# A change to a kernel

A Trainium2 kernel in raw Bass. Each change is traced through the code before it is run; then its result is given, and at the end why.

## The inputs

From the reference program:

~~~python
kernel_name = 'mk_metaformer_d2_conv_nchw256_r2_0f2673'
~~~

The reference program's inputs, by name, type and shape:

~~~text
x: float32 [2, 128, 48, 48]
L0_conv_qkv_w: float32 [384]
L0_conv_qkv_b: float32 [384]
L0_conv_out_w: float32 [128, 128]
L0_conv_pos_table: float32 [225, 8]
L0_ffn_router_w: float32 [8, 128]
L0_ffn_w1: float32 [8, 128, 128]
L0_ffn_b1: float32 [8, 128]
L0_ffn_w2: float32 [8, 128, 128]
L0_ffn_b2: float32 [8, 128]
L1_conv_W1: float32 [1, 1, 9, 1, 1]
L1_conv_W2: float32 [32, 1, 9, 9]
L1_conv_conv1_w: float32 [32, 128]
L1_conv_conv1_b: float32 [32]
L1_conv_conv2_w: float32 [128, 32]
L1_conv_conv2_b: float32 [128]
L1_conv_gn1_g: float32 [32]
L1_conv_gn1_b: float32 [32]
L1_conv_gnm_g: float32 [32]
L1_conv_gnm_b: float32 [32]
L1_conv_gn2_g: float32 [128]
L1_conv_gn2_b: float32 [128]
L1_ffn_gate_w: float32 [128, 16]
L1_ffn_gate_b: float32 [16]
L1_ffn_w1: float32 [16, 128, 256]
L1_ffn_w2: float32 [16, 128, 256]
L1_ffn_w3: float32 [16, 256, 128]
~~~

## The kernel

This version passes the check below. Parts that the changes do not touch are left out, as marked.

~~~python
import concourse.bass as bass
from concourse import mybir
from contextlib import ExitStack
def metaformer_program(nc, x_tok, params, consts, pos_bias, out_wT, conv1_wT, conv2_wT, w2_rows, w1_conv,
                       router_wT, gate_wT, gate_b, moe0_w1, moe0_w2, moe0_b1, moe0_b2, moe1_w12, moe1_w3, out):
    fp32 = mybir.dt.float32
    i32 = mybir.dt.int32
    ALU = mybir.AluOpType
    ACT = mybir.ActivationFunctionType
    AX = mybir.AxisListType.X
    ds = bass.ds
    P = 128
    NB = 2
    IMG = 48
    NT = IMG * IMG
    TT = NT // P
    HEADS, HD, WS, WK = 8, 16, 4, 8
    NW = IMG // WS
    HW_ = NW // 2
    STEPS = 2 * NW
    Q = WS * WS
    KEYS = WK * WK
    GRID = NW + 1
    GROW = GRID * Q
    TG = 3
    NG = TT // TG
    EX = (8, 16)
    RING = 4
    GW = 1
    BITS = 4
    J = -(-((2 * NT + (P - 1) * EX[1]) // P) // RING) * RING
    WORDS = J // RING
    EMAX = max(EX)
    DG = TG * P
# ... lines 35 to 40 stand in the diff
    KX, KA = 9, 3
    names = {}
    ctx = ExitStack()
    with ctx:
        def sb(name, shape, dt=fp32):
            return ctx.enter_context(nc.sbuf_tensor(name, shape, dt))
        def S(name):
            if name not in names:
# ... lines 49 to 62 stand in the diff
        VT = [big[:, o + k * W:o + (k + 1) * W].rearrange("p (n c) -> p n c", c=P) for k in range(4)]
        o += 4 * W
        QBD = [big[:, o + k * W:o + (k + 1) * W].rearrange("p (w m) -> p w m", m=P // 2) for k in range(4)]
        W12 = big[:, 0:EX[1] * 512].rearrange("p (e h) -> p e h", h=512)
        W3 = sb("w3", [P, EX[1], 2, P])
        n = EX[0] * P
        moe0 = sb("moe0_or_conv1", [P, 2 * n])
        W1E, W2E = (moe0[:, k * n:(k + 1) * n].rearrange("p (e c) -> p e c", c=P) for k in range(2))
        B1C = sb("moe0_b1", [P, EX[0]])
        B2D = sb("moe0_b2", [ROWS, DG])
        CM = [sb(f"chan_major{b}", [P, NT]) for b in range(NB)]
        o = 2 * HALF
# ... lines 75 to 81 stand in the diff
        att2 = sb("att2_or_moe", [P, 14 * P])
        PTB = gath[:, 8 * W:12 * W]
# ... lines 84 to 90 stand in the diff
        o += 38 + 224
# ... lines 92 to 97 stand in the diff
        BIAS = sb("pos_bias", [P, KEYS])
        OWT = sb("out_w", [P, P])
        OWP = sb("out_w_parity", [P, 2, P])
# ... lines 101 to 107 left out
        GB = sb("gate_b", [P, EX[1]])
# ... lines 109 to 113 left out
        RT = sb("route", [P, 6, EMAX * TT])
        RS = sb("route_small", [P, 8, EMAX])
        RV = sb("route_rows", [P, 4, TT])
        RV4 = sb("route_packed", [P, J // RING])
        EJ = sb("expert_cmp", [P, EMAX * J // 2])
        EPK = [sb(f"experts_of_tiles{b}", [P, WORDS], i32) for b in range(NB)]
# ... lines 120 to 125 stand in the diff
            views = [att2[:, o + k * width:o + (k + 1) * width] for k in range(n)]
            o += n * width
            return views
        XTS, SG, HID = carve(2, P), carve(2, 256), carve(4, 256)
        W12S = [CM[0][:, k * 512:(k + 1) * 512].rearrange("p (a c) -> p a c", c=P) for k in range(RING)]
        XTS += [CM[0][:, RING * 512 + k * P:RING * 512 + (k + 1) * P] for k in range(2)]
        o = 0
        CMT = [a.rearrange("p (g n) -> p g n", n=P) for a in carve(NB, NG * P)]
# ... lines 134 to 143 stand in the diff
            return a[:, :].rearrange("p (r w h q) -> p r w h q", w=HW_, h=2, q=Q)[:, wy, :, hf, :]
        def attend(step, n):
            def at(k):
                b, s = divmod(n - k, STEPS)
                return (n - k, b, s // 2) if 0 <= b < NB else None
            step(n % 2, at)
# ... lines 150 to 156 left out
        def normed(*ln):
# ... lines 158 to 170 left out
        half, shared = DN // 2, NB * STEPS
        order = [("PRE",), *groups("ST", 0), ("LN", "LNA", 0), ("SQ", "LNA", 0), *groups("ST", 1)[:3], ("LV", "LNA", 0), *groups("LT", "LNA", 0),
                 *groups("ST", 1)[3:], ("LN", "LNA", 1)]
# ... lines 174 to 185 left out
            *every(2, 4, groups("AN", "LR", 0, 0)), (19, ("LG", 0, 1)), (20, ("RC", 0, 1, 0)), (21, ("RE", 0, 1)), *every(22, 1, choice(0, 1, 1, 6)),
# ... lines 187 to 190 left out
            *every(56, 2, groups("AN", "XL", 0)), (61, ("XC", 0)), (62, ("XCE", 0)), (62, ("GN", "XC", 0)), (65, ("GS", "XC", 0)), (67, ("GQ", "XC", 0)),
            (69, ("XCH", 0)), *every(71, 1, taps(0, 0, 54)), (89, ("GN", "XM", 0)), (91, ("GS", "XM", 0)), (93, ("GQ", "XM", 0)), (95, ("XMH", 0)),
            *every(96, 1, [("XU", 0, n) for n in range(4)])])
        order += [*normed("XL", 1), *[("XU", 0, n) for n in range(4, 8)], ("GN", "XU", 0), *groups("XG", 1), ("GS", "XU", 0), ("GQ", "XU", 0),
                  ("XC", 1), ("XCE", 1), ("GN", "XC", 1), ("GS", "XC", 1), ("GQ", "XC", 1), ("XCH", 1), *groups("XUH", 0),
                  *taps(1, 0, 9), *groups("XZ", 0), *groups("AN", "XL", 1), *taps(1, 9, 24), *routing(1, 0), *taps(1, 24, 54),
                  *choice(1, 0, 1, 6), ("GN", "XM", 1), ("GS", "XM", 1), ("RP", 0), ("GQ", "XM", 1), ("XMH", 1), ("RS", 0),
                  *[("XU", 1, n) for n in range(8)], ("GN", "XU", 1), ("GS", "XU", 1), ("GQ", "XU", 1), *groups("XUH", 1), *groups("XZ", 1),
# ... lines 199 to 217 left out
        def ln_wait(eng, *ph):
            k = on_act(*ph)
            eng.wait_ge(S("ln_done_act" if k else "ln_done_dve"), lt_of[k].index(ph) + 1)
        def ln_wait_all(eng, *ln):
            for k in (False, True):
                mine = [g for g in range(NG) if on_act(*ln, g) == k]
                if mine:
                    ln_wait(eng, *ln, mine[-1])
        def t_bank(n):
            return banks[t_banks[n]]
        def t_wait_full(eng, n):
            eng.wait_ge(S("t_full"), n + 1)
        def t_wait_read(eng, n):
            eng.wait_ge(S(f"t_read{t_banks[n]}"), t_turn[n] + 1)
        def t_wait_bank(eng, n):
            if t_turn[n]:
                eng.wait_ge(S(f"t_read{t_banks[n]}"), t_turn[n])
            if n >= behind_attention:
                eng.wait_ge(S("attn_y"), NB * NW)
        def t_wait_all_read(eng, *ph):
            last = [group_no[(*ph, g)] for g in range(NG)]
            for k in sorted({t_banks[n] for n in last}):
                t_wait_read(eng, max(n for n in last if t_banks[n] == k))
# ... lines 241 to 255 left out
        def gn_cols(ph):
            name, b = ph
# ... lines 258 to 268 stand in the diff
                    phases[name](*where)
        def tile_groups(eng, b, step, lag, experts=True):
            E = EX[1]
            words = EPK[b]
            held = eng.alloc_register(name=f"word_before_{eng.engine.name}{b}") if experts else None
            top = 2 ** (BITS * RING) - 1
            word = {}
            def group(q, h, w, first=False, last=False):
                word["before"] = eng.snap(held, min_val=0, max_val=top) if experts and not first else None
                def load():
                    if experts and not last:
                        word["now"] = eng.value_load(words[0:1, ds(w, 1)], min_val=0, max_val=top)
                for r in range(RING if not last else lag):
                    def expert(k):
                        slot = r - k
                        bits = word["now"] if slot >= 0 else word["before"]
                        shift = BITS * (slot % RING)
                        return (bits >> shift) & (E - 1) if shift else bits & (E - 1)
                    step(q * RING + r, r, h, expert, load)
                if experts and not last:
                    eng.reg_mov(held, word["now"])
            n = J // RING
            turns = (n - 2) // 2
            group(0, 0, 0, first=True)
            group(1, 1, 1)
            with eng.Fori(1, turns + 1) as turn:
                for h in range(2):
                    group(turn * 2 + h, h, turn * 2 + h)
            for q in range(2 * turns + 2, n):
                group(q, q % 2, q)
            group(n, n % 2, None, last=True)
        @block.sync
        def _(sp):
            for b in range(NB):
                sp.dma_start(XT[b][:, :, :], x_tok[b]).then_inc(S(f"x_in{b}"), 16)
                if b == 0:
                    sp.dma_start(CON[:, :], consts).then_inc(S("consts_in"), 16)
# ... lines 306 to 311 left out
            sp.dma_start(W1E[:, :, :], moe0_w1).then_inc(S("moe0_in"), 16)
            sp.dma_start(W2E[:, :, :], moe0_w2).then_inc(S("moe0_in"), 16)
            sp.dma_start(B1C[:, :], moe0_b1).then_inc(S("moe0_in"), 16)
            sp.dma_start(B2D[:, :], moe0_b2).then_inc(S("moe0_in"), 16)
            sp.dma_start(W3[:, :, :, :], moe1_w3).then_inc(S("moe1_in"), 16)
            def grid(b):
                return xv_dram[b].rearrange("(y x n) c -> y x n c", y=GRID, x=GRID)
# ... lines 319 to 325 stand in the diff
            def window_right(b):
                v = grid(b)
# ... lines 328 to 331 left out
            def window_bottom(b):
                sp.wait_ge(S(f"window_right{b}"), 16 * WS)
                rows = xv_dram[b].rearrange("(y x a f) c -> y x a (f c)", y=GRID, x=GRID, a=WS)
                sp.dma_start(rows[NW], rows[NW - 1][:, WS - 1:WS].broadcast_to([GRID, WS, WS * P])).then_inc(S(f"window_bottom{b}"), 16)
            def values(n):
# ... lines 337 to 344 left out
                for yb in range(2):
                    src = grid(b)[row + yb][hf:hf + NW].rearrange("(n w x) q c -> w (x q) n c", w=2, x=2)
                    for wl in range(2):
                        p0 = KEYS * wl + 2 * Q * yb
                        sp.dma_start(VT[n % 4][p0:p0 + 2 * Q], src[wl]).then_inc(S(f"v_in{n % 4}"), 16)
# ... lines 350 to 356 stand in the diff
                sp.dma_start(comb_dram[b][P:NG * ROWS, :], CMS[0:NG * ROWS - P, P:2 * P]).then_inc(S(f"comb_stored{b}"), 16)
                sp.wait_ge(S(f"comb_stored{b}"), 32)
                sp.dma_start(CMT[b][0:ROWS, :, :], comb_dram[b].rearrange("(g r) p -> r g p", r=ROWS)).then_inc(S(f"comb_rows{b}"), 16)
            def gates(k):
                b, q = divmod(k, 2 * NG)
                if k >= 3:
# ... lines 363 to 398 stand in the diff
                values(n)
                if n == 3:
# ... lines 401 to 408 left out
            sp.wait_ge(S("probs"), NB * STEPS)
            gates(0)
            sp.wait_ge(S("p_transposed"), NB * STEPS)
            gates(1)
            sp.wait_ge(S("weighed"), NB * STEPS)
            gates(2)
            sp.wait_ge(S("attn_y"), NB * NW)
            sp.wait_ge(S("scores"), NB * STEPS)
            for k in range(3, 4 * NG):
                gates(k)
                if k - 3 < EX[1] // 2:
                    e = 2 * (k - 3)
# ... lines 421 to 442 stand in the diff
                    nc.gpsimd.tensor_tensor(TOEP[:, a * KX:(a + 1) * KX, 32 * r:32 * r + 32], I32.unsqueeze(1).broadcast_to([P, KX, 32]),
                                            W2R[:, 4 * a - r + 3, :].unsqueeze(2).broadcast_to([P, KX, 32]), ALU.mult)
            nc.gpsimd.tensor_scalar(BAND[:, :], DJ[:, 0:32], W1C[:, 1:2], None, ALU.mult).then_inc(S("band"), 1)
            for j in range(1, 7):
                nc.gpsimd.tensor_scalar(BND[:, :], DJ[:, 32 * j:32 * j + 32], W1C[:, j + 1:j + 2], None, ALU.mult).then_inc(S("band"), 1)
                pool.wait_ge(S("band"), 2 * j)
                nc.gpsimd.tensor_tensor(BAND[:, :], BAND[:, :], BND[:, :], ALU.add).then_inc(S("band"), 1)
                pool.wait_ge(S("band"), 2 * j + 1)
            for r in range(4):
                blk = TOEP[32 * r:32 * r + 32, KX + KX // 2, 32 * r:32 * r + 32]
                nc.gpsimd.tensor_tensor(blk, blk, BAND[32 * r:32 * r + 32, :], ALU.add).then_inc(S("toeplitz"), 1)
                pool.wait_ge(S("toeplitz"), r + 1)
            def queries(n, b, row):
                if n % STEPS == 0:
                    pool.wait_ge(S("q_ready"), NG * (b + 1))
# ... lines 458 to 460 left out
                nc.gpsimd.tensor_tensor(out_, of_step(QY[b], row, n % 2).unsqueeze(2).broadcast_to([P, HW_, HEADS // 2, Q]),
                                        HM.unsqueeze(1).unsqueeze(3).broadcast_to([P, HW_, HEADS // 2, Q]),
                                        ALU.mult).then_inc(S("qbd"), 1)
            def shift(n):
# ... lines 465 to 467 left out
                nc.gpsimd.tensor_tensor(sb_, sb_, MXS[:, hf, :].unsqueeze(2).broadcast_to([P, HW_, KEYS]), ALU.subtract).then_inc(S("shifted"), 1)
            def norm(n):
# ... lines 470 to 475 left out
                nc.gpsimd.tensor_tensor(pn, pe_, RRC[:, hf, :].unsqueeze(2).broadcast_to([P, HW_, KEYS]), ALU.mult).then_inc(S("probs"), 1)
            def att(hf, at):
# ... lines 478 to 486 left out
            def add_normed(*ph):
                *ln, g = ph
                b, tiles = ln[-1], slice(g * TG, (g + 1) * TG)
                ln_wait(pool, *ph)
                nc.gpsimd.tensor_tensor(XT[b][:, tiles, :], XT[b][:, tiles, :], TN[b][:, tiles, :], ALU.add).then_inc(S(f"normed_added{b}"), 1)
            def dense(n):
                if n < DN:
# ... lines 494 to 497 left out
                    nc.gpsimd.tensor_tensor(HB[n % DRING], HB[n % DRING], GB_[k % 3][:, n % 4, :], ALU.mult).then_inc(S("gated"), 1)
            def pad(b):
                if b == 1:
                    pool.wait_ge(S("y_used"), DN)
# ... lines 502 to 525 stand in the diff
                hf = n % 2
                if n % STEPS == 0:
                    t_wait_all_read(pe, "LNA", b)
# ... lines 529 to 567 left out
            def att(hf, at):
# ... lines 569 to 597 left out
            def dense(n):
# ... lines 599 to 630 left out
            def route_b(b):
                E = EX[1]
# ... lines 633 to 635 left out
            def moe(b):
                if b == 0:
                    pe.wait_ge(S("moe1_in"), 16 * (1 + EX[1] // 2))
                    for k in range(NB):
                        t_wait_all_read(pe, "RT", 1, k)
                pe.wait_ge(S(f"experts{b}"), 1)
                def tx(j, r, h):
                    if r == 0:
                        pe.wait_ge(S(f"xs_in{h}"), (j - RING * h) * (16 // (2 * RING)) + 16 * (1 + b * through_buffer(h)))
                    if not isinstance(j, int) or b or j >= 2:
                        pe.wait_ge(S("xt_out"), j - 1 + b * J)
                    nc.tensor.transpose(banks[r % 2][:, 0:P], XS[h * RING + r], IDN).then_inc(S("x_transposed"), 1)
                def hid(j, r):
                    pe.wait_ge(S("xt_out"), j + 1 + b * J)
                    pe.wait_ge(S("w12_copied"), j + 1 + b * J)
                    if not isinstance(j, int) or b or j >= 2:
                        pe.wait_ge(S("hid1"), j - 1 + b * J)
                    for a in range(4):
                        ins = nc.tensor.matmul(banks[2 + r % 2][:, a * P:(a + 1) * P], W12S[r][:, a, :], XTS[r][:, :], start=True, stop=True)
                    ins.then_inc(S("h_full1"), 1)
                def ym(j, r, e):
                    if isinstance(j, int) and j == 0 and b == 0:
                        pe.wait_ge(S("routed1"), 1)
                    pe.wait_ge(S("hid1"), j + 1 + b * J)
                    if not isinstance(j, int) or b or j >= 2:
                        pe.wait_ge(S("y_ready"), j - 1 + b * J)
                    for a in range(2):
                        ins = nc.tensor.matmul(banks[6 + r % 2][:, 0:P], HID[r][:, a * P:(a + 1) * P], W3[:, ds(e, 1), a, :],
                                               start=(a == 0), stop=(a == 1))
                    ins.then_inc(S("y_full1"), 1)
                def step(j, r, h, expert, load):
                    ok = lambda k: not isinstance(j, int) or 0 <= j - k < J
                    if ok(0):
                        tx(j, r, h)
                    if ok(2):
                        hid(j - 2, (r + 2) % RING)
                    if r == 0:
                        load()
                    if ok(4):
                        ym(j - 4, r, expert(4))
                tile_groups(pe, b, step, 4)
# ... lines 677 to 682 left out
            def conv1(b):
# ... lines 684 to 709 left out
            def conv2(b, n):
# ... lines 711 to 723 left out
            run(LNA=lambda *w: normed_group(pe, "LNA", *w), A=lambda n: attend(att, n), YA=attended, RT=lambda *w: normed_group(pe, "RT", *w), LG=logits, RX=comb_rows,
                D=dense, RP=route_b, M=moe, XG=lambda *w: normed_group(pe, "XG", *w), XC=conv1, XT=taps, GS=group_stats, XU=conv2, XZ=conv_sum)
        @block.scalar
        def _(act):
# ... lines 728 to 743 left out
            def evac(dst, *ph):
                n, g = group_no[ph], ph[-1]
                t_wait_full(act, n)
                t_read(nc.scalar.activation(dst[:, g * TG * P:(g + 1) * TG * P], t_bank(n)[:, 0:TG * P], ACT.Copy), n)
# ... lines 748 to 773 left out
            def o_out(n, b, row):
# ... lines 775 to 778 left out
                nc.scalar.activation(OS[row % 2][:, :, hf].rearrange("p a w q -> p w a q"), banks[6 + hf][:, 0:192].rearrange("p (w a q) -> p w a q", a=2, q=Q),
                                     ACT.Identity, bias=VB, scale=VW).then_inc(S("o_out"), 1)
            def y_out(b, row):
                act.wait_ge(S("projected"), row + 1 + b * NW)
                nc.scalar.activation(QY[b][:, :].rearrange("p (r w h q) -> p r w h q", w=HW_, h=2, q=Q)[:, row].rearrange("p w h q -> p h w q"),
                                     banks[1][:, 0:NW * Q].rearrange("p (h w q) -> p h w q", h=2, q=Q), ACT.Copy).then_inc(S("attn_y"), 1)
            def att(hf, at):
# ... lines 786 to 793 left out
            def logit_exp(l, b):
# ... lines 795 to 798 left out
                nc.scalar.activation(RT[:, 1, 0:TT * EX[l]], RT[:, 0, 0:TT * EX[l]], ACT.Exp).then_inc(S("logit_exp"), 1)
            def dense(n):
                if n < DN:
                    act.wait_ge(S("h_full"), n + 1)
                    if n >= DRING:
                        act.wait_ge(S("y_used"), n - DRING + 1)
                    e = n % EX[0]
                    nc.scalar.activation(HB[n % DRING], banks[HBANK[n % 2]][:, 0:DG], ACT.Gelu, bias=B1C[:, e:e + 1]).then_inc(S("gelu"), 1)
            def moe(b):
                def xt(j, r):
                    act.wait_ge(S("x_transposed"), j + 1 + b * J)
                    if not isinstance(j, int) or b or j >= RING:
                        act.wait_ge(S("h_full1"), j + 1 - RING + b * J)
                    nc.scalar.activation(XTS[r][:, :], banks[r % 2][:, 0:P], ACT.Copy).then_inc(S("xt_out"), 1)
                def nonlin(j, r):
                    act.wait_ge(S("h_full1"), j + 1 + b * J)
# ... lines 815 to 833 stand in the diff
                nc.scalar.activation(gv[:, 6:7], gv[:, 5:6], ACT.Sqrt).then_inc(S("gn_std"), 1)
            def gn_coef(name, b):
                act.wait_ge(S("gn_coef"), gns.index((name, b)) + 1)
                return {"bias": GVB[b][:, 8:9], "scale": GVB[b][:, 7:8]}
            def conv1(b):
                act.wait_ge(S("conv1"), b + 1)
                if b == 1:
                    act.wait_ge(S("y_used"), DN)
                for hh in range(2):
                    nc.scalar.activation(HC[b][:, hh, :], banks[C1[b][hh]][:, 0:HALF], ACT.Identity, bias=C1B).then_inc(S("hc_ready"), 1)
            def conv_padded(b):
# ... lines 845 to 850 left out
            def conv_mid(b):
# ... lines 852 to 855 left out
            def conv2(b, n):
# ... lines 857 to 859 left out
                nc.scalar.activation(cm[:, hh * NW * NW // 2:(hh + 1) * NW * NW // 2, r, :],
                                     banks[UP[b][n % len(UP[b])]][:, 0:HALF].rearrange("p (n x) -> p n x", x=WS),
                                     ACT.Identity, bias=C2B).then_inc(S("up_out"), 1)
            def conv_out(b, g):
                norm = gn_coef("XU", b)
                cols = slice(g * DG, (g + 1) * DG)
                nc.scalar.activation(QY[b][:, cols], CM[b][:, cols], ACT.Relu, **norm).then_inc(S("z3_ready"), 1)
            def route_a(l, b, g):
                if l == 1:
                    act.wait_ge(S("z3_ready"), (b + 1) * NG)
# ... lines 870 to 876 stand in the diff
            def link(ins):
                chain[0] += 1
                ins.then_inc(S("dve_chain"), 1)
                dve.wait_ge(S("dve_chain"), chain[0])
            tt, ts = nc.vector.tensor_tensor, nc.vector.tensor_scalar
# ... lines 882 to 886 left out
            def layer_norm(*ph):
# ... lines 888 to 898 left out
                ts(lv[:, 3, :], lv[:, 3, :], 1.0 / P, eps, ALU.mult, ALU.add).then_inc(S("ln_var"), 1)
            def coefficients(*ph):
# ... lines 901 to 903 left out
                nc.vector.scalar_tensor_tensor(lv[:, 6, :], lv[:, 0, :], -1.0, lv[:, 5, :], ALU.mult, ALU.mult).then_inc(S("ln_coef"), 1)
# ... lines 905 to 912 left out
            def prepare():
                dve.wait_ge(S("consts_in"), 64)
                ts(QS[:, 0:1], QW, HD ** -0.5, None, ALU.mult)
                ts(QS[:, 1:2], QB, HD ** -0.5, None, ALU.mult).then_inc(S("q_scaled"), 1)
# ... lines 917 to 929 left out
            def edges(k):
# ... lines 931 to 933 left out
                rows = KG[k].rearrange("p y (x a e) -> p y a x e", a=WS, e=WS)
# ... lines 935 to 953 left out
            def att(hf, at):
# ... lines 955 to 958 left out
            def add_group(m, b, g):
                t_wait_full(dve, m)
                xt = XT[b][:, g * TG:(g + 1) * TG, :]
# ... lines 962 to 967 left out
            def route_views(l):
                E = EX[l]
                return (lambda k: RT[:, k, 0:TT * E].rearrange("p (t e) -> p t e", e=E), [RV[:, k, :] for k in range(4)],
                        lambda v: v.unsqueeze(2).broadcast_to([P, TT, E]), lambda v: v.unsqueeze(1).broadcast_to([P, TT, E]))
            def choose(l, b, piece):
# ... lines 973 to 975 left out
                if piece == 0:
# ... lines 977 to 982 left out
                    else:
# ... lines 984 to 986 left out
                        tt(row(0), row(0), over_e(v[0]), ALU.subtract).then_inc(S("logit_shift"), 1)
# ... lines 988 to 992 left out
                if piece in (2, 3):
# ... lines 994 to 999 left out
                    if k == 0:
                        link(nc.vector.scalar_tensor_tensor(row(1), row(2), -2.0, row(1), ALU.mult, ALU.add))
                if piece == 4:
                    if l:
                        tt(row(5), row(2), row(3), ALU.add).then_inc(S("chosen"), 1)
                    link(tt(v[2], v[0], v[1], ALU.add))
# ... lines 1006 to 1015 stand in the diff
                    parts = [RT[:, k, 0:c].rearrange("p (g t e) -> p g t e", e=E, t=TG) for k in range(2)]
                    tt(COMB[:, :, :, :].rearrange("p g e t -> p g t e"), parts[0], parts[1], ALU.add).then_inc(S("comb_set"), 1)
            def comb_rows(b):
# ... lines 1019 to 1025 left out
            def dense(n):
                if n >= DLAG and (n - DLAG) % EX[0] == EX[0] - 1:
                    added((n - DLAG) // EX[0])
            def added(gg):
                b, g = divmod(gg, NG)
                dve.wait_ge(S(f"normed_added{b}"), g + 1)
                dve.wait_ge(S("y_used"), EX[0] * (gg + 1))
                xt = XT[b][:, g * TG:(g + 1) * TG, :]
                tt(xt, xt, banks[YBANK[gg % 2]][:, 0:DG].rearrange("p (t c) -> p t c", c=P), ALU.add).then_inc(S("y_read"), 1)
# ... lines 1035 to 1040 left out
            def slots(b):
# ... lines 1042 to 1080 left out
                nc.vector.tensor_copy(EPK[b][:, :], RV4[:, 0:WORDS]).then_inc(S(f"experts{b}"), 1)
            def moe(b):
                def weights(j, r, e):
                    if not isinstance(j, int) or b or j >= RING:
                        dve.wait_ge(S("h_full1"), j + 1 - RING + b * J)
                    nc.vector.tensor_copy(W12S[r].rearrange("p a c -> p (a c)"),
                                          W12[:, ds(e, 1), :].rearrange("p a c -> p (a c)")).then_inc(S("w12_copied"), 1)
                def first(j, r):
                    dve.wait_ge(S("silu"), j + 1 + b * J)
# ... lines 1090 to 1101 stand in the diff
                    dve.wait_ge(S("moe1_in"), 16 * (1 + EX[1] // 2))
                dve.wait_ge(S(f"experts{b}"), 1)
# ... lines 1104 to 1118 stand in the diff
                    ins = nc.vector.bn_stats(GST[:, k, :], a)
                link(ins)
                link(nc.vector.bn_aggr(gv[:, 2:4], GST[:, 0:len(chunks), :]))
                ts(gv[:, 0:1], gv[:, 2:3], 1.0, None, ALU.mult)
                link(tt(gv[:, 4:5], gv[:, 2:3], gv[:, 2:3], ALU.mult))
                tt(gv[:, 1:2], gv[:, 4:5], gv[:, 3:4], ALU.add).then_inc(S("gn_in"), 1)
# ... lines 1125 to 1129 left out
                ts(gv[:, 5:6], gv[:, 5:6], 1e-5, None, ALU.add).then_inc(S("gn_var"), 1)
# ... lines 1131 to 1134 left out
                tt(gv[:, 8:9], beta, gv[:, 10:11], ALU.subtract).then_inc(S("gn_coef"), 1)
            def conv1(b):
                dve.wait_ge(S("hc_ready"), 2 * (b + 1))
                gn(("XC", b), [HC[b][:, hh, :] for hh in range(2)], N1G, N1B)
            def conv_mid(b):
                dve.wait_ge(S("conv2"), b + 1)
                dve.wait_ge(S("hp_ready"), b + 1)
                gn(("XM", b), [banks[TAP[b][hh]][:, 0:HALF] for hh in range(2)], NMG, NMB)
            def conv2(b):
# ... lines 1144 to 1146 left out
            def conv_sum(b, g):
                if g == 0:
                    dve.wait_ge(S(f"normed_added{b}"), 2 * NG)
                add_group(group_no[("XZ", b, g)], b, g)
                t_wait_read(dve, group_no[("XZ", b, g)])
# ... lines 1152 to 1156 left out
def constants():
    import numpy as np
    P, E, J, TT = 128, 16, 52, 18
    p = np.arange(P)
    j = np.arange(7)[:, None, None] + 1
    d = ((p[None, :, None] % 32) - np.arange(32)[None, None, :] + 4 == j)
    cols = [np.eye(P), p[:, None] < p[None, :], np.ones((P, P)),
            ((p[:, None] % 32) // 2 == (p[None, :] % 32) // 2) / 8.0, (p[:, None] // 8 == p[None, :] // 8) / 8.0,
# ... lines 1165 to 1171 stand in the diff
    import concourse.bacc as _bacc
    from concourse import mybir as _mybir
    from concourse.bass_utils import run_bass_kernel_spmd as _run
    a = {k: np.asarray(v) for k, v in inputs.items()}
    P = 128
# ... lines 1177 to 1186 left out
    w2_rows = np.zeros((4, 32, 12, 9), np.float32)
    for r in range(4):
        for m in range(12):
            if 0 <= m - 3 + r < 9:
                w2_rows[r, :, m] = w2[:, m - 3 + r]
    b2_rows = np.zeros((8, 3, 3, P), np.float32)
    for t in range(3):
        b2_rows[:, t, t] = a["L0_ffn_b2"]
    bc = lambda v: np.broadcast_to(v, (P,) + v.shape)
    arrays = {
        "x_tok": x, "params": params, "consts": constants(), "pos_bias": pos_bias,
        "out_wT": a["L0_conv_out_w"].T, "conv1_wT": a["L1_conv_conv1_w"].T, "conv2_wT": np.tile(a["L1_conv_conv2_w"].T, (4, 1)),
        "w2_rows": w2_rows.reshape(P, 12, 9), "w1_conv": bc(a["L1_conv_W1"].reshape(9)),
        "router_wT": a["L0_ffn_router_w"].T, "gate_wT": a["L1_ffn_gate_w"], "gate_b": bc(a["L1_ffn_gate_b"]),
        "moe0_w1": a["L0_ffn_w1"].transpose(1, 0, 2), "moe0_w2": a["L0_ffn_w2"].transpose(1, 0, 2),
        "moe0_b1": a["L0_ffn_b1"].T, "moe0_b2": b2_rows.reshape(24, 3 * P),
        "moe1_w12": np.concatenate([a["L1_ffn_w1"], a["L1_ffn_w2"]], axis=2).transpose(1, 0, 2),
        "moe1_w3": a["L1_ffn_w3"].reshape(16, 2, P, P).transpose(2, 0, 1, 3),
    }
    nc = _bacc.Bacc("TRN2", target_bir_lowering=False, num_devices=1)
    args = []
    for name in arrays:
        arrays[name] = np.ascontiguousarray(arrays[name])
        args.append(nc.dram_tensor("in_" + name, arrays[name].shape, _mybir.dt.from_np(arrays[name].dtype), kind="ExternalInput").ap())
    args.append(nc.dram_tensor("out", (2, P, 18, P), _mybir.dt.float32, kind="ExternalOutput").ap())
# ... lines 1212 to 1215 left out
~~~

## The check

Each version is built for the chip and then run in the instruction-level simulator with its race detector on. The run must end, and the outputs must be finite and agree with the reference within bounds. A version can fail by a data race, a semaphore race, a deadlock, NaN or inf, wrong values, a read of memory that it has not written, or a refusal by the build. The simulator fills memory that was never written with NaN and refuses most reads of bytes that still belong to an earlier tile.

## Change 1, to the kernel above

~~~diff
--- before.py
+++ after.py
@@ -35,6 +35,8 @@
     DN = NB * NG * EX[0]
     DLAG, DRING = 4, 5
     ROWS = EX[0] * TG
+    XR = P + 2
+    YRING = 2 * TT // RING
     C4 = 32
     CB, CX = NW + 2, IMG + 8
     HALF = NT // 4 // 2
@@ -49,14 +51,15 @@
                 names[name] = ctx.enter_context(nc.semaphore(name))
             return names[name]
         banks = [ctx.enter_context(nc.psum_tensor(f"bank{i}", [P, 512], fp32)) for i in range(8)]
-        xs_dram = [nc.dram_tensor(f"sorted_x{b}", (J * P, P), fp32).ap() for b in range(NB)]
-        ys_dram = [nc.dram_tensor(f"sorted_y{b}", (J * P, P), fp32).ap() for b in range(NB)]
+        xs_dram = [nc.dram_tensor(f"sorted_x{b}", (J * P, XR), fp32).ap() for b in range(NB)]
+        yt_dram = [nc.dram_tensor(f"returned{b}", (2 * NT + P, P), fp32).ap() for b in range(NB)]
         xv_dram = [nc.dram_tensor(f"windows{b}", (GRID * GROW, P), fp32).ap() for b in range(NB)]
         comb_dram = [nc.dram_tensor(f"combine{b}", (NG * ROWS, P), fp32).ap() for b in range(NB)]
         XT = [sb(f"residual{b}", [P, TT, P]) for b in range(NB)]
-        TN = [sb(f"normed{b}", [P, TT, P]) for b in range(NB)]
+        TNR = [sb(f"normed{b}", [P, TT, XR]) for b in range(NB)]
+        TN = [a[:, :, 0:P] for a in TNR]
         QY = [sb(f"qy{b}", [P, NT]) for b in range(NB)]
-        big = sb("padded_or_w12", [P, EX[1] * 512 + 4 * RING * P])
+        big = sb("padded_or_w12", [P, EX[1] * 512 + DRING * DG])
         KG = [big[:, b * GRID * GROW:(b + 1) * GRID * GROW].rearrange("p (y n) -> p y n", n=GROW) for b in range(NB)]
         W = HW_ * KEYS
         o = NB * GRID * GROW
@@ -75,7 +78,7 @@
         HC = [sb("conv_mid", [P, 2, HALF]), moe0[:, 0:o].rearrange("p (h n) -> p h n", n=HALF)]
         HP = [sb("conv_padded", [P, CB, CX]), moe0[:, o:o + CB * CX].rearrange("p (a x) -> p a x", x=CX)]
         gath = sb("gathered_or_att", [P, 2 * TT * P])
-        G = [gath[:, k * TT * P:(k + 1) * TT * P].rearrange("p (t c) -> p t c", c=P) for k in range(2)]
+        YR = [gath[:, k * P:(k + 1) * P] for k in range(YRING * RING)]
         GB_ = [gath[:, k * 4 * DG:(k + 1) * 4 * DG].rearrange("p (e n) -> p e n", n=DG) for k in range(3)]
         SB_, PE_ = ([gath[:, (2 * k + h) * W:(2 * k + h + 1) * W] for h in range(2)] for k in range(2))
         PN_ = [gath[:, (4 + k) * W:(5 + k) * W] for k in range(4)]
@@ -84,7 +87,7 @@
         PTS = [PTB[:, 2 * h * W:2 * (h + 1) * W].rearrange("p (n w m) -> p n w m", w=2, m=P) for h in range(2)]
         OS = [att2[:, (2 + h) * W:(3 + h) * W].rearrange("p (a h w q) -> p a h w q", a=2, h=2, q=Q) for h in range(2)]
         TOEP = sb("toeplitz", [P, KA * KX, P])
-        CON = sb("consts", [P, 5 * P + HEADS // 2 + 2 + 32 + 7 * 32 + EMAX + J + TT + RING])
+        CON = sb("consts", [P, 5 * P + HEADS // 2 + 2 + 32 + 7 * 32 + EMAX + J + TT + RING + TT + RING])
         IDN, TRI, ONE, G2, G8 = (CON[:, k * P:(k + 1) * P] for k in range(5))
         o = 5 * P
         HM, PAR, I32, DJ = CON[:, o:o + 4], CON[:, o + 4:o + 6], CON[:, o + 6:o + 38], CON[:, o + 38:o + 38 + 224]
@@ -92,6 +95,7 @@
         REV, JI, T128 = CON[:, o:o + EMAX], CON[:, o + EMAX:o + EMAX + J], CON[:, o + EMAX + J:o + EMAX + J + TT]
         o += EMAX + J + TT
         POW = CON[:, o:o + RING]
+        HOME, TRASH = CON[:, o + RING:o + RING + TT], CON[:, o + RING + TT:o + 2 * RING + TT]
         PRM = sb("params", [P, 16])
         (QW, QB, KW, KB, VW, VB, C1B, N1G, N1B, NMG, NMB, C2B, N2G, N2B) = (PRM[:, k:k + 1] for k in range(14))
         QS = sb("q_scaled", [P, 2])
@@ -120,6 +124,9 @@
         COMB = sb("combine", [P, NG, EX[0], TG])
         POS = [sb(f"slot{b}", [P, 2, TT], i32) for b in range(NB)]
         GATE = [sb(f"gate{b}", [P, 2, TT]) for b in range(NB)]
+        NEXT = [sb(f"second_tail{b}", [P, TT, 2]) for b in range(NB)]
+        HOMES = [sb(f"home_of_slot{b}", [P, J], i32) for b in range(NB)]
+        GSLOT = [sb(f"gate_of_slot{b}", [P, J]) for b in range(NB)]
         o = 0
         def carve(n, width):
             nonlocal o
@@ -134,10 +141,11 @@
         CMS = carve(1, 2 * P)[0]
         o = EX[1] * 512
         HB = [big[:, o + k * DG:o + (k + 1) * DG] for k in range(DRING)]
-        XG, YG = ([big[:, o + (2 * k + h) * RING * P:o + (2 * k + h + 1) * RING * P].rearrange("p (r c) -> p r c", c=P)
-                   for h in range(2)] for k in range(2))
-        XS, YS = ([g[h][:, r, :] for h in range(2) for r in range(RING)] for g in (XG, YG))
-        ZER = sb("zeros", [P, 512])
+        XG = [big[:, o + h * RING * XR:o + (h + 1) * RING * XR].rearrange("p (r c) -> p r c", c=XR) for h in range(2)]
+        XS = [XG[h][:, r, 0:P] for h in range(2) for r in range(RING)]
+        YL = [[a[:, k * 6 * P:(k + 1) * 6 * P] for a in pair for k in range(NG // 2)]
+              for pair in (QY, [t[:, :, :].rearrange("p t c -> p (t c)") for t in TNR])]
+        ZER = sb("pad_rows", [P, RING, XR])
         GST = sb("gn_stats", [P, 6, 6])
         GVB = [sb(f"gn_values{b}", [P, 12]) for b in range(NB)]
         def of_step(a, wy, hf):
@@ -258,11 +266,12 @@
             return banks[{"XC": C1, "XM": TAP, "XU": UP}[name][b][0]][:, DG:DG + 2]
         def through_buffer(h):
             return (J // RING + 1 - h) // 2
-        def ys_free(eng, b, j, r, h):
-            if r == 0 and (not isinstance(j, int) or b or j // RING >= 2):
-                eng.wait_ge(S(f"ys_out{h}"), (j - RING * h) * (16 // (2 * RING)) + 16 * b * through_buffer(h))
-        def gather_part(t):
-            return t // TG if t < TT - 1 else NG
+        def ring_turn(b, q):
+            return divmod(b * (J // RING) + q, YRING)
+        def y_rows_out(eng, b):
+            last = b * (J // RING) + J // RING - 1
+            for k in range(YRING):
+                eng.wait_ge(S(f"y_sent{k}"), 16 * RING * ((last - k) // YRING + 1))
         def run(**phases):
             for name, *where in order:
                 if name in phases:
@@ -319,7 +328,7 @@
             def windows_out(b):
                 ln_wait_all(sp, "LNA", b)
                 two = grid(b)[0:NW].rearrange("(g two) x n c -> two g x n c", two=2)
-                tn = TN[b][:, :, :].rearrange("p (g k) c -> p k g c", k=TG)
+                tn = TN[b].rearrange("p (g k) c -> p k g c", k=TG)
                 for k, half, x0, p0, p1 in ((0, 0, 0, 0, P), (1, 0, 8, 0, P // 2), (1, 1, 0, P // 2, P), (2, 1, 4, 0, P)):
                     dst = two[half][:, x0:x0 + (p1 - p0) // Q].rearrange("g x n c -> (x n) g c")
                     sp.dma_start(dst, tn[p0:p1, k]).then_inc(S(f"window_rows{b}"), 16)
@@ -350,7 +359,7 @@
             def zero_fill(b):
                 v = xs_dram[b].rearrange("(n r p) c -> n p r c", p=P, r=RING)
                 for n in range(J // RING):
-                    sp.dma_start(v[n], ZER[:, :].rearrange("p (r c) -> p r c", c=P)).then_inc(S(f"sorted_zero{b}"), 16)
+                    sp.dma_start(v[n], ZER[:, :, :]).then_inc(S(f"sorted_zero{b}"), 16)
             def combine_rows(b):
                 t_wait_read(sp, group_no[("RX", b)])
                 sp.dma_start(comb_dram[b][0:P, :], CMS[:, 0:P]).then_inc(S(f"comb_stored{b}"), 16)
@@ -363,36 +372,21 @@
                     sp.wait_ge(S("gated"), 4 * (k - 2))
                 rows = comb_dram[b][q * 4 * TG:(q + 1) * 4 * TG, :].rearrange("r p -> (r p)")
                 sp.dma_start(GB_[k % 3].rearrange("p e n -> p (e n)"), rows.unsqueeze(0).broadcast_to([P, 4 * DG])).then_inc(S(f"gates{k % 3}"), 16)
-            def moe(b):
-                n = J // RING
-                ys = ys_dram[b].rearrange("(q r p) c -> q p r c", p=P, r=RING)
-                def load(q, h, b=b):
-                    xs = xs_dram[b].rearrange("(q r p) c -> q p r c", p=P, r=RING)
-                    if not isinstance(q, int) or q >= 2:
-                        sp.wait_ge(S("x_transposed"), RING * (q - 1) + b * J)
-                    elif b:
-                        sp.wait_ge(S("x_transposed"), b * J)
-                    sp.dma_start(XG[h], xs[ds(q, 1)].rearrange("o p r c -> p (o r) c")).then_inc(S(f"xs_in{h}"), 16)
-                def store(q, h):
-                    sp.wait_ge(S("y_ready"), RING * (q + 1) + b * J)
-                    sp.dma_start(ys[ds(q, 1)].rearrange("o p r c -> p (o r) c"), YG[h]).then_inc(S(f"ys_out{h}"), 16)
-                def load_first(b):
-                    sp.wait_ge(S(f"scattered{b}"), 16 * 2 * TT)
-                    for q in range(2):
-                        load(q, q, b)
-                if b == 0:
-                    load_first(0)
-                turns = (n - 2) // 2
-                with sp.Fori(0, turns) as turn:
-                    for h in range(2):
-                        load(turn * 2 + (2 + h), h)
-                        store(turn * 2 + h, h)
-                for q in range(2 * turns, n):
-                    if q + 2 < n:
-                        load(q + 2, q % 2)
-                    elif q == n - 1 and b == 0:
-                        load_first(1)
-                    store(q, q % 2)
+            def sorted_rows(b, q):
+                xs = xs_dram[b].rearrange("(q r p) c -> q p r c", p=P, r=RING)
+                if q == 0:
+                    sp.wait_ge(S(f"scattered{b}"), 16 * TT)
+                if q >= 2 or b:
+                    sp.wait_ge(S("x_transposed"), RING * max(q - 1, 0) + b * J)
+                    sp.wait_ge(S("tails_read"), max(q - 1, 0) + b * (J // RING))
+                sp.dma_start(XG[q % 2], xs[q]).then_inc(S(f"xs_in{q % 2}"), 16)
+            def returned_rows(b):
+                y_rows_out(sp, b)
+                for k in range(NB if b == 0 else 0):
+                    t_wait_all_read(sp, "XZ", k)
+                rows = yt_dram[b][0:2 * NT, :].rearrange("(p g n) c -> g p (n c)", g=NG, n=2 * TG)
+                for g in range(NG):
+                    sp.dma_start(YL[b][g], rows[g]).then_inc(S(f"y_back{g}"), 16)
             windows_out(0)
             window_right(0)
             for n in range(NB * STEPS):
@@ -421,22 +415,27 @@
                     sp.dma_start(W12[:, e:e + 2], moe1_w12[:, e:e + 2]).then_inc(S("moe1_in"), 16)
                 if k == 2 * NG - 1:
                     combine_rows(1)
-            sp.wait_ge(S("zeros_set"), 1)
+            sp.wait_ge(S("zeros_set"), 2)
             for b in range(NB):
                 zero_fill(b)
-            moe(0)
-            moe(1)
-            for b in range(NB):
-                for g in range(NG):
-                    sp.wait_ge(S("out_ready"), b * NG + g + 1)
-                    sp.dma_start(out[b, :, g * TG:(g + 1) * TG, :], XT[b][:, g * TG:(g + 1) * TG, :]).then_inc(S("out_stored"), 16)
+            for q in range(J // RING):
+                sorted_rows(0, q)
+            for q in range(J // RING):
+                sorted_rows(1, q)
+            returned_rows(0)
+            returned_rows(1)
             sp.wait_ge(S("out_stored"), 16 * NB * NG)
         @block.gpsimd
         def _(pool):
-            nc.gpsimd.memset(ZER[:, :], 0.0).then_inc(S("zeros_set"), 1)
+            nc.gpsimd.memset(ZER[:, :, :], 0.0).then_inc(S("zeros_set"), 1)
             nc.gpsimd.memset(HP[0][:, :, :], 0.0).then_inc(S("pad_zero"), 1)
             nc.gpsimd.memset(PTB, 0.0).then_inc(S("pt_zero"), 1)
             pool.wait_ge(S("consts_in"), 64)
+            pool.wait_ge(S("zeros_set"), 1)
+            nc.gpsimd.tensor_scalar(ZER[:, :, P], TRASH, 1.0, None, ALU.mult).then_inc(S("zeros_set"), 1)
+            for b in range(NB):
+                nc.gpsimd.tensor_scalar(TNR[b][:, :, P], HOME, 1.0, None, ALU.mult).then_inc(S("homes_set"), 1)
+                nc.gpsimd.tensor_scalar(NEXT[b][:, :, 0], HOME, float(TG), None, ALU.add).then_inc(S("homes_set"), 1)
             pool.wait_ge(S("small_in"), 16 * 7)
             for a in range(KA):
                 for r in range(4):
@@ -502,24 +501,31 @@
                     nc.gpsimd.memset(HP[1][:, :, :], 0.0).then_inc(S("pad_zero"), 1)
             def scatter(b):
                 pool.wait_ge(S(f"routed{b}"), 1)
+                pool.wait_ge(S("first_gates"), b + 1)
+                pool.wait_ge(S("homes_set"), 2 * NB)
                 pool.wait_ge(S(f"sorted_zero{b}"), 16 * (J // RING))
+                half = TT // 2
+                def rows(k, t, done):
+                    nc.gpsimd.indirect_dma_start(xs_dram[b], bass.IndirectOffsetOnAxis(ap=POS[b][:, k, t:t + 1], axis=0),
+                                                 TNR[b][:, t, :], None).then_inc(S(done), 16)
                 for t in range(TT):
-                    for k in range(2):
-                        nc.gpsimd.indirect_dma_start(xs_dram[b], bass.IndirectOffsetOnAxis(ap=POS[b][:, k, t:t + 1], axis=0),
-                                                     TN[b][:, t, :], None).then_inc(S(f"scattered{b}"), 16)
-            def gather(b):
+                    rows(0, t, f"first_sent{b}{t // half}")
                 for h in range(2):
-                    pool.wait_ge(S(f"ys_out{h}"), 16 * (b + 1) * through_buffer(h))
-                if b == 0:
-                    pool.wait_ge(S("gated"), DN)
-                for t in range(TT):
-                    if b and t % TG == 0:
-                        pool.wait_ge(S("out_ready"), t // TG + 1)
-                    for k in range(2):
-                        nc.gpsimd.indirect_dma_start(G[k][:, t, :], None, ys_dram[b],
-                                                     bass.IndirectOffsetOnAxis(ap=POS[b][:, k, t:t + 1], axis=0)
-                                                     ).then_inc(S(f"gathered{gather_part(t)}"), 16)
-            run(A=lambda n: attend(att, n), AN=add_normed, D=dense, XC=pad, RS=scatter, F=gather)
+                    part = slice(h * half, (h + 1) * half)
+                    pool.wait_ge(S(f"first_sent{b}{h}"), 16 * half)
+                    nc.gpsimd.tensor_scalar(TNR[b][:, part, P:XR], NEXT[b][:, part, :], 1.0, None, ALU.mult).then_inc(S("second_tails"), 1)
+                    pool.wait_ge(S("second_tails"), 2 * b + h + 1)
+                    for t in range(h * half, (h + 1) * half):
+                        rows(1, t, f"scattered{b}")
+            def send_back(b):
+                for j in range(J):
+                    k = ring_turn(b, j // RING)[1]
+                    if j % RING == 0:
+                        pool.wait_ge(S("tails_read"), b * (J // RING) + j // RING + 1)
+                    pool.wait_ge(S("y_ready"), b * J + j + 1)
+                    nc.gpsimd.indirect_dma_start(yt_dram[b], bass.IndirectOffsetOnAxis(ap=HOMES[b][:, j:j + 1], axis=0),
+                                                 YR[k * RING + j % RING], None).then_inc(S(f"y_sent{k}"), 16)
+            run(A=lambda n: attend(att, n), AN=add_normed, D=dense, XC=pad, RS=scatter, M=send_back)
         @block.tensor
         def _(pe):
             def scores(n, b, row):
@@ -815,19 +821,27 @@
                     if not isinstance(j, int) or b or j >= 2:
                         act.wait_ge(S("hid1"), j - 1 + b * J)
                     nc.scalar.activation(SG[r % 2][:, :], banks[2 + r % 2][:, 0:256], ACT.Silu).then_inc(S("silu"), 1)
-                def tail(j, r, h):
+                def tail(j, r):
+                    turn, k = ring_turn(b, j // RING)
                     act.wait_ge(S("y_full1"), j + 1 + b * J)
-                    ys_free(act, b, j, r, h)
-                    nc.scalar.activation(YS[h * RING + r], banks[6 + r % 2][:, 0:P], ACT.Copy).then_inc(S("y_ready"), 1)
-                def step(j, r, h, expert, load):
-                    ok = lambda k: not isinstance(j, int) or 0 <= j - k < J
-                    if ok(0):
-                        xt(j, r)
-                    if ok(2):
-                        nonlin(j - 2, (r + 2) % RING)
-                    if ok(4):
-                        tail(j - 4, r, 1 - h)
-                tile_groups(act, b, step, 4, experts=False)
+                    if r == 0:
+                        act.wait_ge(S("tails_read"), b * (J // RING) + j // RING + 1)
+                        if turn:
+                            act.wait_ge(S(f"y_sent{k}"), 16 * RING * turn)
+                    nc.scalar.activation(YR[k * RING + r], banks[6 + r % 2][:, 0:P], ACT.Identity, scale=GSLOT[b][:, j:j + 1]).then_inc(S("y_ready"), 1)
+                if b == 0:
+                    act.wait_ge(S("gated"), DN)
+                for j in range(J + 4):
+                    if j < J:
+                        xt(j, j % RING)
+                    if 0 <= j - 2 < J:
+                        nonlin(j - 2, (j - 2) % RING)
+                    if j >= 4:
+                        tail(j - 4, j % RING)
+            def store(b):
+                for g in range(NG):
+                    act.wait_ge(S("out_ready"), b * NG + g + 1)
+                    nc.scalar.dma_start(out[b, :, g * TG:(g + 1) * TG, :], XT[b][:, g * TG:(g + 1) * TG, :]).then_inc(S("out_stored"), 16)
             def gn_sqrt(name, b):
                 gv, n = GVB[b], gns.index((name, b))
                 act.wait_ge(S("gn_var"), n + 1)
@@ -870,7 +884,7 @@
                 evac(CM[b], "RT", l, b, g)
             act.wait_ge(S("consts_in"), 64)
             run(SQ=sqrt_of, LT=normalize, LNA=lna, A=lambda n: attend(att, n), RT=route_a, RE=logit_exp, D=dense, M=moe,
-                XG=lambda b, g: evac(QY[b], "XG", b, g), XCE=conv1, GQ=gn_sqrt, XCH=conv_padded, XMH=conv_mid, XU=conv2, XUH=conv_out)
+                XG=lambda b, g: evac(QY[b], "XG", b, g), XCE=conv1, GQ=gn_sqrt, XCH=conv_padded, XMH=conv_mid, XU=conv2, XUH=conv_out, F=store)
         @block.vector
         def _(dve):
             chain = [0]
@@ -1006,10 +1020,13 @@
                     if l == 0:
                         link(nc.vector.tensor_scalar_max(v[2], v[2], 1e-12))
                     link(nc.vector.reciprocal(v[3], v[2]))
-                    tt(GATE[b][:, 0, :], v[0], v[3], ALU.mult)
-                    ins = tt(GATE[b][:, 1, :], v[1], v[3], ALU.mult)
                     if l == 0:
-                        link(ins)
+                        tt(GATE[b][:, 0, :], v[0], v[3], ALU.mult)
+                        link(tt(GATE[b][:, 1, :], v[1], v[3], ALU.mult))
+                    else:
+                        dve.wait_ge(S("homes_set"), 2 * NB)
+                        tt(TNR[b][:, :, P + 1], v[0], v[3], ALU.mult)
+                        tt(NEXT[b][:, :, 1], v[1], v[3], ALU.mult).then_inc(S("first_gates"), 1)
                 if piece == 5 and l == 0:
                     tt(row(0), row(2), over_e(GATE[b][:, 0, :]), ALU.mult)
                     link(tt(row(1), row(3), over_e(GATE[b][:, 1, :]), ALU.mult))
@@ -1090,12 +1107,18 @@
                     if not isinstance(j, int) or b or j >= RING:
                         dve.wait_ge(S("y_full1"), j + 1 - RING + b * J)
                     tt(HID[r][:, :], SG[r % 2][:, :], banks[2 + r % 2][:, 256:512], ALU.mult).then_inc(S("hid1"), 1)
+                def tails(j, h):
+                    dve.wait_ge(S(f"xs_in{h}"), (j - RING * h) * (16 // (2 * RING)) + 16 * (1 + b * through_buffer(h)))
+                    nc.vector.tensor_copy(HOMES[b][:, ds(j, RING)], XG[h][:, :, P])
+                    nc.vector.tensor_copy(GSLOT[b][:, ds(j, RING)], XG[h][:, :, P + 1]).then_inc(S("tails_read"), 1)
                 def step(j, r, h, expert, load):
                     ok = lambda k: not isinstance(j, int) or 0 <= j - k < J
                     if r == 0:
                         load()
                     if ok(0):
                         weights(j, r, expert(0))
+                        if r == RING - 1:
+                            tails(j - r, h)
                     if ok(2):
                         first(j - 2, (r + 2) % RING)
                 if b == 0:
@@ -1104,15 +1127,10 @@
                 tile_groups(dve, b, step, 4)
             def combine(b):
                 for g in range(NG):
-                    for part in range(g, g + (2 if g == NG - 1 else 1)):
-                        tiles = [t for t in range(g * TG, (g + 1) * TG) if gather_part(t) == part]
-                        dve.wait_ge(S(f"gathered{part}"), 16 * 2 * len(tiles) * (b + 1))
-                        for k in range(2):
-                            for t in tiles:
-                                ins = nc.vector.scalar_tensor_tensor(XT[b][:, t, :], G[k][:, t, :], GATE[b][:, k, t:t + 1], XT[b][:, t, :], ALU.mult, ALU.add)
-                            if k == 0:
-                                link(ins)
-                    ins.then_inc(S("out_ready"), 1)
+                    xt = XT[b][:, g * TG:(g + 1) * TG, :].rearrange("p t c -> p (t c)")
+                    dve.wait_ge(S(f"y_back{g}"), 16 * (b + 1))
+                    link(tt(xt, xt, YL[b][g][:, 0:DG], ALU.add))
+                    tt(xt, xt, YL[b][g][:, DG:2 * DG], ALU.add).then_inc(S("out_ready"), 1)
             def gn(ph, chunks, gamma, beta):
                 gv, n = GVB[ph[1]], gns.index(ph)
                 for k, a in enumerate(chunks):
@@ -1165,7 +1183,8 @@
             (p[:, None] // 16) % 4 == np.arange(4)[None, :], (p[:, None] // 16) % 2 == np.arange(2)[None, :],
             p[:, None] % 32 == np.arange(32)[None, :], d.transpose(1, 0, 2).reshape(P, 224),
             np.broadcast_to(E - np.arange(E), (P, E)), np.broadcast_to(np.arange(J), (P, J)),
-            np.broadcast_to(128 * np.arange(TT), (P, TT)), np.broadcast_to(16 ** np.arange(4), (P, 4))]
+            np.broadcast_to(128 * np.arange(TT), (P, TT)), np.broadcast_to(16 ** np.arange(4), (P, 4)),
+            p[:, None] * 2 * TT + np.arange(TT) // 3 * 6 + np.arange(TT) % 3, np.broadcast_to(2 * TT * P + p[:, None], (P, 4))]
     return np.ascontiguousarray(np.concatenate([np.asarray(c, np.float32) for c in cols], axis=1))
 def kernel(**inputs):
     import numpy as np
~~~

### Trace

1. Hunks in order.
   - Constants: `XR`=130, `YRING`=9.
   - DRAM and SBUF: `xs_dram` rows widen to 130 and `yt_dram` replaces `ys_dram`. `TN` becomes a view of `TNR`, and `big` shrinks.
   - `YR` (36 tiles) replaces `G` in `gath`. `CON` grows by `HOME` and `TRASH`. `NEXT`, `HOMES` and `GSLOT` are new. `XG` widens, `YL` overlays `QY` and `TNR`, and `ZER` is reshaped.
   - Helpers: `ring_turn`, `y_rows_out`.
   - SP: `windows_out`, `zero_fill`, `sorted_rows`, `returned_rows`; the stores leave SP.
   - Pool: tail setup, two-stage `scatter`, `send_back` on `y_sent{k}`.
   - Act: `tail` scales by `GSLOT`; `store` is added under `F`.
   - DVE: gates go into `TNR` and `NEXT`; `tails` and a new `combine` on `y_back{g}`.
   - Constants array: two new columns groups.

2. Sizes. 4608+2032=6640, and 6640//128=51, rounded up to J=52, so there are 13 groups. `gath` has 4608 columns and `YR` uses 36*128=4608. `big` is 8192+1920=10112. `QBD` ends at 5408+1536+1536=8480, and `XG` ends at 8192+1040=9232. `QY` holds 3*768=2304, and a flattened `TNR` has 2340. All fit. Net SBUF growth is about 1 KiB per partition, and the total cannot be formed from the print.

3. Constants. `HOME` follows `POW` by RING and has 18 columns; `TRASH` has 4. The array appends widths 18 and 4 in that order. `HOME` is 36p+6(t//3)+t%3, and the second choice adds 3. `returned_rows` reads row 36p+6g+n, so n 0..2 is the first choice and 3..5 the second. `combine` adds columns 0:384 and 384:768, which matches. The largest index is 4608+127=4735 in 4736 rows.

4. Are tails complete before a scatter? DVE waits `homes_set` >= 4, writes `TNR[..P+1]` and `NEXT[..1]`, then increments `first_gates`. Pool waits `first_gates` >= b+1 and `homes_set` >= 4. The second tails overwrite `TNR[..P:XR]` only after `first_sent{b}{h}` reaches 16*9, and the second rows wait `second_tails` 2b+h+1. The semaphore is separate per b and h, so each wait counts a whole set. The question closes on `pool.wait_ge(S(f"first_sent{b}{h}"), 16 * half)`.

5. Pad rows. `ZER` is memset, Pool waits 1, the trash index brings `zeros_set` to 2, and SP waits 2. The gate column stays 0.0. Inside one `send_back` DMA the trash rows differ per partition. Across DMAs, last tiles of several experts can both name row 4735, and nothing orders neighbouring sends. That is a write-write overlap on rows never read. The scatters of the passing code were also unordered on one DRAM tensor but hit distinct rows, so how the detector treats dynamic rows is not shown. This stays an open, lesser suspicion.

6. `XG` loads. For q=2, SP waits `x_transposed` >= 4 and `tails_read` >= 1, so group 0 was read by PE and DVE. For b=1, q=0 it waits 52 and 13. DVE `tails` at group q waits 8q+16 for even q: 16 at q=0, 32 at q=2, 112 at q=12. With b=1 the offset is 16*7. Odd q gives 8(q-1)+16, with 16*6 added for b=1. No later load on a half starts before both readers passed, so `xs_in` is sound.

7. Act and the output ring. `tail` for q=0 runs at step 4 and needs `tails_read` >= 1, made at DVE step 3, which needs only silu of tile 1. At q=9 the turn is 1 and k=0, and it waits `y_sent0` >= 64. At q=13 (b=1, q=0), k=4 and it waits `y_sent4` >= 64. So no turn starts before the former turn landed. `gath` still serves as `GB_` earlier, closed by `act.wait_ge(S("gated"), DN)`. `Identity` with a `[P,1]` scale fits the ACTIVATE's per-partition scale operand.

8. Completion levels in `y_rows_out`. For b=0, last=12, so k 0..3 get 128 and k 4..8 get 64. For b=1, last=25, so k 0..7 get 192 and k=8 gets 128. Counting q%9 over 13 and 26 groups gives the same figures. Because each later turn is held by act's `y_sent` wait, the b=0 levels cannot be met by b=1 sends.

9. Targets of the return. b=0 writes `QY`, after `t_wait_all_read(sp, "XZ", k)` for both k. b=1 writes `TNR`, whose scatters had finished before `sorted_rows(1, 0)` passed `scattered1`. The two batches use separate buffers, so `combine(0)` and the b=1 return do not touch the same bytes.

10. Which increments can meet `y_back{g}`? `returned_rows(0)` issues six DMAs, one per g, each `.then_inc(S(f"y_back{g}"), 16)`. `returned_rows(1)` then runs `y_rows_out(sp, 1)` and issues six more on the same six semaphores. Between them SP waits only on `y_sent{k}`. It waits neither for `y_back{g}` >= 16 nor for `out_ready`. `y_sent` at 192 says that Pool's sends landed, and nothing about the b=0 loads from `yt_dram[0]`.

11. The waiter is `dve.wait_ge(S(f"y_back{g}"), 16 * (b + 1))`. For b=0 it asks for 16. With the b=0 load at, say, 10 and the b=1 load contributing 6, the value 16 appears while part of `YL[0][g]` is missing. The Trainium skill, on DMA semaphores ("Why a DMA increments its semaphore by 16 and not by 1"), says that two DMAs in flight sharing one semaphore can satisfy a wait early. It also says that completion is not FIFO per issuing engine, so both being on SP closes nothing.

12. Could an indirect chain order them? The `y_sent` increments come from Pool's DMAs, which depend on act and DVE `moe(1)` work. None of those consumes `y_back`, unless `combine(0)` stood before moe(1). The removed gather had `pool.wait_ge(S("out_ready"), t // TG + 1)` for b=1, which held the second batch's increments until the first had been consumed. That wait went with the block.

13. Could the order of phases matter? If `F` for b=0 stood before `M` for b=1 on DVE, `combine(0)` would wait for a return that SP issues only after `sorted_rows(1, 12)`. That in turn needs `tails_read` from moe(1), and the kernel would hang. The deciding `order` entries are left out, so no verdict rests on them.

14. Stores on act follow `out_ready` b*6+g+1, and SP's final wait takes the total of 12 stores, which is sound. `HOMES` and `GSLOT` are written once per b before `tails_read`, and both readers wait on it.

15. Weighing. Values, indices, ring levels and initial writes agree. The trash-row overlap is possible but depends on unseen detector treatment. The clearest fault is the `y_back{g}` pair: two unordered DMAs increment one semaphore while DVE waits for the first count. The simulated timing would probably still give right numbers, but the race check should object to the semaphore. The forecast is a semaphore race.

Verdict before the run: it fails with a semaphore race (chance of passing: 30 in 100).

### Result

The version failed with a data race.

~~~text
RaceCondition: Single-core race (core 0)
WRITE(returned0) without proper synchronization with prior op WRITE(returned0) that updates y_sent0 to 32, but this WRITE only waited on y_sent0 >= 0. Both are SDMA packets (numbered per (queue, engine) ring, over the whole run, in the order their producers registered them): prior is packet #73 on SWDGE queue 0 (qPoolDynamic) engine 14; current is packet #75 on SWDGE queue 0 (qPoolDynamic) engine 14: same ring (engine 14), but no packet from #73 up to (not including) #75 carries DMB or WB, and a bit on the later packet itself orders nothing before it. Remedy: DMB or WB on the earlier packet (o [cut]
Prior Instruction I-1440 :  PL DMACopy out=[dt.float32@returned0_set:[[128, 4736], [1, 128]]] in=[dt.float32@gathered_or_att_set+128:[[4608, 128], [1, 128]], dt.int32@home_of_slot0_set+1:[[52, 128], [1, 1]], R[Pool_last_index_1438]] queue=qPoolDynamic mode=Copy oob_is_err=True cce_op=AluOpType.bypass single_packet=False ant_dge_precooked=False  update:S[y_sent0]+=16
Current Instruction I-1448 :  PL DMACopy out=[dt.float32@returned0_set:[[128, 4736], [1, 128]]] in=[dt.float32@gathered_or_att_set+384:[[4608, 128], [1, 128]], dt.int32@home_of_slot0_set+3:[[52, 128], [1, 1]], R[Pool_last_index_1446]] queue=qPoolDynamic mode=Copy oob_is_err=True cce_op=AluOpType.bypass single_packet=False ant_dge_precooked=False  update:S[y_sent0]+=16
~~~

## Trying a fix

Step 5 found it: sends of tiles 1 and 3 (`home_of_slot0_set+1`, `+3`; packets #73, #75, both feeding `y_sent0`) share trash rows of `returned0`. The remedy's text is cut. Each padding slot needs its own row. Steps 10-11's `y_back{g}` overlap needs a wait too.

~~~diff
--- before.py
+++ after.py
@@ -53,5 +53,5 @@
         banks = [ctx.enter_context(nc.psum_tensor(f"bank{i}", [P, 512], fp32)) for i in range(8)]
         xs_dram = [nc.dram_tensor(f"sorted_x{b}", (J * P, XR), fp32).ap() for b in range(NB)]
-        yt_dram = [nc.dram_tensor(f"returned{b}", (2 * NT + P, P), fp32).ap() for b in range(NB)]
+        yt_dram = [nc.dram_tensor(f"returned{b}", (2 * NT + J * P, P), fp32).ap() for b in range(NB)]
         xv_dram = [nc.dram_tensor(f"windows{b}", (GRID * GROW, P), fp32).ap() for b in range(NB)]
         comb_dram = [nc.dram_tensor(f"combine{b}", (NG * ROWS, P), fp32).ap() for b in range(NB)]
@@ -387,4 +387,6 @@
                 rows = yt_dram[b][0:2 * NT, :].rearrange("(p g n) c -> g p (n c)", g=NG, n=2 * TG)
                 for g in range(NG):
+                    if b:
+                        sp.wait_ge(S(f"y_back{g}"), 16 * b)
                     sp.dma_start(YL[b][g], rows[g]).then_inc(S(f"y_back{g}"), 16)
             windows_out(0)
@@ -433,5 +435,5 @@
             pool.wait_ge(S("consts_in"), 64)
             pool.wait_ge(S("zeros_set"), 1)
-            nc.gpsimd.tensor_scalar(ZER[:, :, P], TRASH, 1.0, None, ALU.mult).then_inc(S("zeros_set"), 1)
+            nc.gpsimd.tensor_scalar(ZER[:, :, P], TRASH, float(J), None, ALU.add).then_inc(S("zeros_set"), 1)
             for b in range(NB):
                 nc.gpsimd.tensor_scalar(TNR[b][:, :, P], HOME, 1.0, None, ALU.mult).then_inc(S("homes_set"), 1)
@@ -1110,5 +1112,5 @@
                 def tails(j, h):
                     dve.wait_ge(S(f"xs_in{h}"), (j - RING * h) * (16 // (2 * RING)) + 16 * (1 + b * through_buffer(h)))
-                    nc.vector.tensor_copy(HOMES[b][:, ds(j, RING)], XG[h][:, :, P])
+                    nc.vector.scalar_tensor_tensor(HOMES[b][:, ds(j, RING)], JI[:, ds(j, RING)], TRASH[:, 0:1], XG[h][:, :, P], ALU.add, ALU.min)
                     nc.vector.tensor_copy(GSLOT[b][:, ds(j, RING)], XG[h][:, :, P + 1]).then_inc(S("tails_read"), 1)
                 def step(j, r, h, expert, load):
@@ -1185,5 +1187,5 @@
             np.broadcast_to(E - np.arange(E), (P, E)), np.broadcast_to(np.arange(J), (P, J)),
             np.broadcast_to(128 * np.arange(TT), (P, TT)), np.broadcast_to(16 ** np.arange(4), (P, 4)),
-            p[:, None] * 2 * TT + np.arange(TT) // 3 * 6 + np.arange(TT) % 3, np.broadcast_to(2 * TT * P + p[:, None], (P, 4))]
+            p[:, None] * 2 * TT + np.arange(TT) // 3 * 6 + np.arange(TT) % 3, np.broadcast_to(2 * TT * P + J * p[:, None], (P, 4))]
     return np.ascontiguousarray(np.concatenate([np.asarray(c, np.float32) for c in cols], axis=1))
 def kernel(**inputs):
~~~

Padding at partition p of tile j now goes to 4608+52p+j, at most 11263 of 11264 rows. The marker 4608+52p+52 exceeds every such row of its partition, and real homes stay below 4608, so `ALU.min` keeps them. SBUF does not grow. The second return's increments follow the first's. Risks: two register-held offsets in one DVE instruction, its int32 output, and faults still hidden behind this race. Passing is likelier than not. Chance of passing: 72 in 100.

The patched version passed the check.

The run confirms that separate padding rows pass the check without any new wait between the sends of `send_back`; the patched version was not run on a chip. The patch cures the overlap at the rows themselves and keeps the change. Separate rows are one cure, not a need: a wait between two sends that can name the same row would order them as well. The wait on `y_back{g}` holds the second return's load of each `g` until the first return's load of that `g` has landed. Neither that hunk nor the need for it was tested alone.

## Why change 1 failed

Rows decide the case, together with a rule of the rings: a write that follows an earlier write on one ring is not ordered after it, and nothing is ordered across DMA engines. `send_back` waits for no neighbouring send. Before the change no padding row was shared: `store` wrote whole blocks of `ys_dram`, each to its own rows, and the gather only read.

The patched version puts no new wait between sends and passes, so the checker tells the rows apart. A chip would lose nothing through the shared rows: `returned_rows` reads only `yt_dram[b][0:2 * NT, :]`, so either write may land last.

The trace in hindsight. Step 5 reached the cause but left it open as "lesser", and step 15 ranked it as only possible.

A count settles it. The 52 tiles hold 6656 slots for 4608 assignments, so each batch has 2048 pad slots for 128 trash rows. Some row is therefore named by at least 16 of the 52 tiles. Two of those tiles must lie within one turn of the ring, nine groups of four tiles, where no `y_sent` wait orders them. Step 15's forecast of a semaphore race named the wrong kind of failure. Step 7 also has a harmless slip: at DVE step 3 `tails` stands before `first(1)`, so it needs only the silu of tile 0, not of tile 1.

Steps 10 and 11 named a second hazard, the shared `y_back{g}`. An increment that a wait did not count is safe if it is ordered after the wait or after the increments counted, and the second return's were ordered after neither. The omitted `order` cannot close this: SP issues both returns outside `run`, and `combine(0)` ahead of DVE's `moe(1)` would hang, as step 13 found. Whether the checker would report it was not run. In the patched version SP waits for `y_back{g}` at 16 before the second return, which orders those increments after the counted ones.

To carry over. When a change scatters padding to dump rows through indirect DMAs, count pad slots against dump rows and look for a wait between any two sends that can name the same row. This checker reports such overlapping writes even if the rows are never read.
